# A change to a kernel

A Trainium2 kernel in raw Bass. Each change is traced through the code before it is run; then its result is given, and at the end why.

## The inputs

From the reference program:

~~~python
kernel_name = 'mk_xattn_ffn_d1_seqx_r4_1ec210'
~~~

The reference program's inputs, by name, type and shape:

~~~text
x: float32 [4, 512, 512]
ctx_512: float32 [4, 1601, 128]
L0_xattn_Wq: float32 [2048, 512]
L0_xattn_w_kc_q: float32 [16, 128, 384]
L0_xattn_w_kc_kv: float32 [16, 128, 128]
L0_xattn_W_qr: float32 [16, 384, 64]
L0_xattn_W_kr: float32 [16, 128, 64]
L0_xattn_Wo: float32 [512, 2048]
L0_ffn_router_w: float32 [512, 8]
L0_ffn_router_b: float32 [8]
L0_ffn_expert_w: float32 [8, 512, 512]
L0_ffn_expert_b: float32 [8, 512]
L0_ffn_proj_w: float32 [512, 512]
L0_ffn_proj_b: float32 [512]
L0_ffn_norm_w: float32 [512]
~~~

## The kernel

This version passes the check below. Parts that the changes do not touch are left out, as marked.

~~~python
from contextlib import ExitStack
import numpy as np
import concourse.bass as bass
from concourse import mybir
F32 = mybir.dt.float32
F32R = mybir.dt.float32r
U32 = mybir.dt.uint32
ACT = mybir.ActivationFunctionType
ALU = mybir.AluOpType
AX = mybir.AxisListType
P = 128
B, S, D = 4, 512, 512
L, C = 1601, 128
H, K, CQ, R = 16, 128, 384, 64
E = 8
LT = (L + P - 1) // P
LR = L - (LT - 1) * P
ST = S // P
KD = D // P
QT = CQ // P
CH = 402
CHUNKS = [(c * CH, min(CH, L + 1 - c * CH), min(CH, L - c * CH)) for c in range(4)]
GROUPS = [range(4 * g, min(4 * g + 4, LT)) for g in range(4)]
HW = S // 2
NT = B * ST
LN_EPS, RMS_EPS = 1e-5, 1e-6
# ... lines 27 to 32 stand in the diff
    def has(self, d):
        return self.h is None or 0 <= self.h + d < H
def heads_of(eng, b, step, first=True, last=True):
    n0 = b * H
    for h in (0, 1):
        step(Place(h, n0 + h, h % 2, stored=None if first else b))
    with eng.Fori(1, H // 2 - 1) as i:
        for p in (0, 1):
            step(Place(None, n0 + i * 2 + p, p))
    for h in range(H - 2, H + 1):
        step(Place(h, n0 + h, h % 2, next_batch=None if last else b + 1))
def batches(eng, step):
    step(0, True, False)
    with eng.Fori(1, B - 1) as b:
        step(b, False, False)
    step(B - 1, False, True)
def pairs(eng, step):
    for p in (0, 1):
        step(0, p, p, True)
    with eng.Fori(1, H // 2) as i:
        for p in (0, 1):
            step(i, p, i * 2 + p, False)
def build(nc, x, kv, w_first, w_fold, w_score, router_w, router_b, expert_w, expert_b, proj_w,
          proj_b, norm_w, rope_q, rope_k, iota, out):
    with ExitStack() as ctx:
        sem = lambda name: ctx.enter_context(nc.semaphore(name))
        x1_dram = nc.dram_tensor("x1_scratch", (P, NT, D), F32).ap()
        fold_g = nc.dram_tensor("g_scratch", (H, P, CQ), F32).ap()
        fold_o = nc.dram_tensor("wo_scratch", (H, P, D), F32).ap()
        folds_stored = sem("folds_stored")
        x1_stored = sem("x1_stored")
# ... lines 64 to 74 stand in the diff
    score_in = [sb(f"score_in{p}", [R, CQ + C]) for p in (0, 1)]
    fold_out = [sb(f"fold_out{p}", [P, CQ + D]) for p in (0, 1)]
    bank = [mem.enter_context(nc.psum_tensor(f"fold_ps{i}", [P, 512], F32)) for i in range(4)]
    loaded, made_g, made_o = [sem("fold_loaded0"), sem("fold_loaded1")], sem("made_g"), sem("made_o")
    copied_g, copied_o = sem("copied_g"), sem("copied_o")
    with nc.Block() as block:
        @block.sync
        def _(sp):
            def step(i, p, n, first):
                if p == 0 and not first:
                    sp.wait_ge(made_o, i * 2)
                sp.dma_start(fold_in[p][:], w_fold[bass.ds(n, 1)].rearrange("a p n -> (a p) n")).then_inc(loaded[p], 16)
                sp.dma_start(score_in[p][:], w_score[bass.ds(n, 1)].rearrange("a p n -> (a p) n")).then_inc(loaded[p], 16)
            pairs(sp, step)
        @block.tensor
        def _(pe):
            def step(i, p, n, first):
# ... lines 92 to 95 left out
                for m in range(QT):
                    mm = nc.tensor.matmul(bank[2 * p][:, m * P:(m + 1) * P], score_in[p][:, m * P:(m + 1) * P],
                                          score_in[p][:, CQ:CQ + C], start=True, stop=True)
                mm.then_inc(made_g, 1)
                nc.tensor.matmul(bank[2 * p + 1][:], fold_in[p][:, 0:C], fold_in[p][:, C:C + D],
# ... lines 101 to 103 left out
        def _(dve):
            def step(i, p, n, first):
# ... lines 106 to 108 left out
                nc.vector.tensor_copy(fold_out[p][:, 0:CQ], bank[2 * p][:, 0:CQ]).then_inc(copied_g, 1)
            pairs(dve, step)
        @block.scalar
        def _(act):
            def step(i, p, n, first):
# ... lines 114 to 116 left out
                nc.scalar.activation(fold_out[p][:, CQ:CQ + D], bank[2 * p + 1][:], ACT.Copy).then_inc(copied_o, 1)
                act.wait_ge(copied_o, n + 1)
                act.wait_ge(copied_g, n + 1)
                act.dma_start(fold_g[bass.ds(n, 1)].rearrange("a p n -> (a p) n"), fold_out[p][:, 0:CQ]).then_inc(folds_stored, 16)
# ... lines 121 to 153 stand in the diff
    sums = sb("sums", [P, 2, ST, 4])
    rsum = sb("rsum", [P, 1])
    recip = sb("recip", [P, 2, ST])
    stats = sb("stats", [P, ST, 6])
    mv = sb("mv", [P, ST, 2])
    var = sb("var", [P, ST])
    std = sb("std", [P, ST])
    rstd = sb("rstd", [P, ST])
    with ExitStack() as shared:
        sh = lambda name, shape: shared.enter_context(nc.sbuf_tensor(name, shape, F32))
        kv_r, kv_t = sh("kv_r", [P, LT, C]), sh("kv_t", [P, LT, C])
    eT = [pair(f"eT{f}", [P, LT, HW]) for f in (0, 1)]
    psum = lambda name, shape: mem.enter_context(nc.psum_tensor(name, shape, F32))
    score_bank = psum("score_bank", [P, 4, 512])
    turn_bank = [psum(f"turn_bank{i}", [P, 4, P]) for i in (0, 1)]
    ctx_bank = psum("ctx_bank", [P, S])
    item_bank = psum("item_bank", [P, 512])
    tables_in, kv_loaded, x_in = sem("tables_in"), sem("kv_loaded"), sem("x_in")
    rotary_in = sem("rotary_in")
    wq_loaded, wr_loaded, wo_loaded = sem("wq_loaded"), sem("wr_loaded"), sem("wo_loaded")
    ident_zero, ident_ready, pad_ready = sem("ident_zero"), sem("ident_ready"), sem("pad_ready")
    stat_made, var_ready, eps_added, std_ready, rstd_ready, xn_ready = (sem("stat_made"), sem("var_ready"),
        sem("eps_added"), sem("std_ready"), sem("rstd_ready"), sem("xn_ready"))
    kv_mult, kv_roped, kv_hi, kv_lo = sem("kv_mult"), sem("kv_roped"), sem("kv_hi"), sem("kv_lo")
    pro_turned, pro_hi, pro_lo = sem("pro_turned"), sem("pro_hi"), sem("pro_lo")
    wq_hi, wq_lo, wo_hi, wo_lo = sem("wq_hi"), sem("wq_lo"), sem("wo_hi"), sem("wo_lo")
    wr_hi, wr_lo = sem("wr_hi"), sem("wr_lo")
    scores_ready, max_part, nmax_ready = sem("scores_ready"), sem("max_part"), sem("nmax_ready")
    exp_done, sum_done, recip_done = sem("exp_done"), sem("sum_done"), sem("recip_done")
    e_turned, e_hi, e_lo = sem("e_turned"), sem("e_hi"), sem("e_lo")
    pv_done, ctx_hi, ctx_lo = sem("pv_done"), sem("ctx_hi"), sem("ctx_lo")
    qa_ready, qa_hi, qa_lo = sem("qa_ready"), sem("qa_hi"), sem("qa_lo")
    qb_ready, rope_mult, rope_sum = sem("qb_ready"), sem("rope_mult"), sem("rope_sum")
    rope_hi, rope_lo = sem("rope_hi"), sem("rope_lo")
    qc_ready, qc_hi, qc_lo = sem("qc_ready"), sem("qc_hi"), sem("qc_lo")
    op_ready, op_done = sem("op_ready"), sem("op_done")
    f32 = lambda ap: ap.bitcast(F32)
    with nc.Block() as block:
        @block.sync
        def _(sp):
            one = lambda t, h: t[bass.ds(h, 1)].rearrange("a p n -> (a p) n")
            def load_inputs(b, first):
                if not first:
                    sp.wait_ge(op_done, b * 64 - 60)
                sp.dma_start(x_next[:], x[bass.ds(b, 1)].rearrange("a (t p) d -> p (a t) d", p=P)).then_inc(x_in, 16)
                if first:
                    sp.dma_start(trig_k[:], rope_k).then_inc(rotary_in, 16)
                sp.wait_ge(pad_ready, b + 1)
                kv_b = kv[bass.ds(b, 1)]
                sp.dma_start(kv_in[:, 0:LT - 1, :], kv_b[:, 0:(LT - 1) * P].rearrange("a (t p) c -> p (a t) c", p=P)).then_inc(kv_loaded, 16)
                sp.dma_start(kv_in[0:LR, LT - 1, :], kv_b[:, (LT - 1) * P:L].rearrange("a p c -> (a p) c")).then_inc(kv_loaded, 16)
            def load_weights(b, first, last):
                def load_query(h, free):
                    if free is not None:
                        sp.wait_ge(wq_lo, free)
                    sp.dma_start(wq_in[:], one(w_first, h)[:, 0:D]).then_inc(wq_loaded, 16)
                def load_rotary(h, free):
                    if free is not None:
                        sp.wait_ge(wr_lo, free)
                    sp.dma_start(wr_in[:, 0:CQ], one(w_first, h)[:, D:WQ]).then_inc(wr_loaded, 16)
                    sp.dma_start(wr_in[:, CQ:2 * CQ], one(fold_g, h)).then_inc(wr_loaded, 16)
                def load_out(h, free):
                    if free is not None:
                        sp.wait_ge(wo_lo, free)
                    sp.dma_start(wo_in[:], one(fold_o, h)).then_inc(wo_loaded, 16)
                n0 = b * H
# ... lines 220 to 227 left out
                with sp.Fori(2, H - 2) as h:
# ... lines 229 to 231 left out
                load_rotary(H - 1, n0 + H - 1)
                load_out(H - 3, n0 + H - 3)
                load_out(H - 2, n0 + H - 2)
                if not last:
                    load_inputs(b + 1, False)
                load_out(H - 1, n0 + H - 1)
            load_inputs(0, True)
            sp.dma_start(cos_q[:], rope_q[0]).then_inc(tables_in, 16)
# ... lines 240 to 245 stand in the diff
            pool.wait_ge(ident_zero, 1)
            nc.gpsimd.affine_select(out=ident[:], in_=ident[:], compare_op=ALU.not_equal, fill=1.0, base=0,
                                    pattern=[[-1, P]], channel_multiplier=1).then_inc(ident_ready, 1)
            def low(out, full, high):
                return nc.gpsimd.tensor_tensor(out, full, f32(high), ALU.subtract)
            def first_low(n):
                pool.wait_ge(wq_hi, n + 1)
                low(wq[1][:], wq_in[:], wq[0][:]).then_inc(wq_lo, 1)
            def rotary_low(n):
                pool.wait_ge(wr_hi, n + 1)
                low(wr[1][:], wr_in[:], wr[0][:]).then_inc(wr_lo, 1)
            def rope(n, m):
                pool.wait_ge(rope_mult, n * 3 + max(2, m + 1))
                nc.gpsimd.tensor_tensor(straight[:, m, :], straight[:, m, :], turned_q[:, m, :], ALU.add).then_inc(rope_sum, 1)
            def rope_low(n, m):
                pool.wait_ge(rope_hi, n * 3 + (m + 1))
                low(qr[1][:, m, :], straight[:, m, :], qr[0][:, m, :]).then_inc(rope_lo, 1)
            def head(at):
# ... lines 264 to 266 left out
                if at.has(-1):
                    pool.wait_ge(wo_hi, n)
                    low(wo[1][:], wo_in[:], wo[0][:]).then_inc(wo_lo, 1)
                if at.has(2):
                    first_low(n + 2)
                if at.has(1):
                    rope(n + 1, 0)
                    rope(n + 1, 1)
                    rope_low(n + 1, 0)
                    rope_low(n + 1, 1)
                    rope(n + 1, 2)
                    rope_low(n + 1, 2)
            def batch(b, first, last):
                n0 = b * H
# ... lines 281 to 286 stand in the diff
        def _(pe):
            def split_product(out, w, xx, first, last):
                nc.tensor.matmul(out, w[0], xx[0], start=first, stop=False)
                nc.tensor.matmul(out, w[0], xx[1], start=False, stop=False)
                return nc.tensor.matmul(out, w[1], xx[0], start=False, stop=last)
            def chain_a(n, part):
                if part[0] == 0:
                    pe.wait_ge(wq_lo, n + 1)
                for k in part:
                    w = [t[:, k * P:(k + 1) * P] for t in wq]
                    mm = split_product(item_bank[:], w, [t[:, k, :] for t in xnT], k == 0, k == KD - 1)
                if part[-1] == KD - 1:
# ... lines 299 to 307 left out
            def chain_c(n):
                pe.wait_ge(rope_mult, n * 3 + 3)
                for m in range(QT):
                    if m != 1:
                        pe.wait_ge(rope_lo, n * 3 + max(2, m + 1))
                    w = [t[:, CQ + m * P:CQ + (m + 1) * P] for t in wr]
                    mm = split_product(item_bank[:], w, [t[:, m, :] for t in qr], m == 0, m == QT - 1)
                mm.then_inc(qc_ready, 1)
            def scores(at, t, c):
                lo, width, _ = CHUNKS[c]
                if t == 0 and c == 0:
                    pe.wait_ge(qc_lo, at.n + 1)
                if t > 0 or at.h != 0:
                    pe.wait_ge(exp_done, at.n * 16 + (4 * t + c - 3))
                q = [w[:, t * P:(t + 1) * P] for w in qc[at.p]]
                split_product(score_bank[:, c, 0:width], q, [k[:, lo:lo + width] for k in kvT], True, True).then_inc(scores_ready, 1)
            def turn(n, h, t, g, added=None):
                if g < 3:
                    last_key = min((GROUPS[g][-1] + 1) * P, L)
# ... lines 327 to 329 left out
                if added is not None:
                    pe.wait_ge(op_done, added)
                for i, lt in enumerate(GROUPS[g]):
                    rows = min(P, L - lt * P)
                    mm = nc.tensor.transpose(turn_bank[g % 2][0:rows, i, :], e32[t % 2][:, lt * P:lt * P + rows], ident[:])
                mm.then_inc(e_turned, 1)
            def context(n, half, part, first=False):
# ... lines 337 to 342 left out
                for lt in range(LT):
                    rows = min(P, L - lt * P)
                    mm = nc.tensor.matmul(out, kvl[kp][0:rows, lt, :], eT[half][ep][0:rows, lt, :],
                                          start=(part == 0 and lt == 0), stop=(part == 2 and lt == LT - 1))
                if part == 2:
                    mm.then_inc(pv_done, 1)
            def project(at, j):
# ... lines 350 to 359 left out
                split_product(out, [t[:, j * P:(j + 1) * P] for t in ctxT], [t[:] for t in wo], True, True).then_inc(op_ready, 1)
            def outputs_before(n, t, bank, any_before):
                before, heads = (t - 1, 1) if t > 0 else (ST - 1, 2)
                those = [j for j in range(ST) if OUT_STAGE[j] == before and j % 2 == bank]
                return n * 4 + (those[-1] + 1 - heads * 4) if those and any_before else None
            def head(at):
                n = at.n
                for t in range(ST):
                    for c in range(4):
# ... lines 369 to 372 left out
                        if t == 0 and at.has(-1):
                            turn(n - 1, None, ST - 1, c, outputs_before(n, 0, c, at.has(-2)))
                    if t == 0:
                        if at.has(-1):
                            context(n - 1, 0, 2)
                        if at.has(1):
                            chain_a(n + 1, range(0, KD))
# ... lines 380 to 405 left out
            def turn_inputs(b, first, g):
# ... lines 407 to 414 left out
                else:
                    if g == 4:
                        pe.wait_ge(kv_roped, b * 2 + 2)
                    for i, lt in enumerate(GROUPS[g - 4]):
                        mm = nc.tensor.transpose(turn_bank[g % 2][:, i, :], kv_r[:, lt, :], ident[:])
                mm.then_inc(pro_turned, 1)
            def batch(b, first, last):
                n0 = b * H
# ... lines 423 to 425 left out
                chain_a(n0, range(KD))
# ... lines 427 to 436 left out
        def _(act):
            def hi(out, in_):
                return nc.scalar.activation(out, in_, ACT.Copy)
            def chain_hi(n, m):
                act.wait_ge(rope_sum, n * 3 + (m + 1))
                hi(qr[0][:, m, :], straight[:, m, :]).then_inc(rope_hi, 1)
            def turn_hi(n, h, t, g):
# ... lines 444 to 448 left out
                hi(eT[half][0][0:rows, 4 * g:4 * g + k, (t % 2) * P:(t % 2 + 1) * P], turn_bank[g % 2][0:rows, 0:k, :]).then_inc(e_hi, 1)
            def query_weights_hi(n, first=False):
# ... lines 451 to 453 left out
                hi(wq[0][:], wq_in[:]).then_inc(wq_hi, 1)
            def rotary_weights_hi(n, first=False):
# ... lines 456 to 458 left out
                hi(wr[0][:], wr_in[:]).then_inc(wr_hi, 1)
            def context_hi(n, half):
                act.wait_ge(pv_done, n * 2 + (half + 1))
                cols = slice(half * HW, (half + 1) * HW)
                hi(ctxT[0][:, cols], ctx_bank[:, cols]).then_inc(ctx_hi, 1)
            def head(at):
                n = at.n
                for t in range(ST):
                    if t == 2 and at.has(-1):
                        context_hi(n - 1, 1)
                    for g in range(4):
                        if t > 0 and at.has(0):
                            turn_hi(n, at.h, t - 1, g)
                        if t == 0 and at.has(-1):
                            turn_hi(n - 1, None, ST - 1, g)
# ... lines 474 to 482 left out
                    if t == 0 and at.h == H and at.next_batch is not None:
                        norm_root(at.next_batch)
                    if t == 3 and at.has(1):
                        act.wait_ge(qc_ready, n + 2)
                        hi(qc[1 - at.p][0][:], item_bank[:]).then_inc(qc_hi, 1)
                    if at.has(0):
                        act.wait_ge(nmax_ready, n * 4 + (t + 1))
                        for c, (lo, _, width) in enumerate(CHUNKS):
                            nc.scalar.activation(e32[t % 2][:, lo:lo + width], score_bank[:, c, 0:width], ACT.Exp,
                                                 bias=nmax[:, at.p, t:t + 1],
                                                 accum_out=sums[:, at.p, t, c:c + 1]).then_inc(exp_done, 1)
                    if t == 0 and at.has(1):
                        act.wait_ge(qa_ready, n + 2)
                        hi(qk[0][:], item_bank[:]).then_inc(qa_hi, 1)
                    if t == 1 and at.has(-1):
# ... lines 498 to 500 left out
                        hi(wo[0][:], wo_in[:]).then_inc(wo_hi, 1)
# ... lines 502 to 506 left out
            def inputs_hi(b, g):
                act.wait_ge(pro_turned, b * 8 + (g + 1))
                if g < 4:
                    hi(xnT[0][:, :, g * P:(g + 1) * P], turn_bank[g % 2][:]).then_inc(pro_hi, 1)
                else:
                    k = len(GROUPS[g - 4])
                    lo = GROUPS[g - 4][0] * P
                    hi(kvT[0][:, lo:lo + k * P], turn_bank[g % 2][:, 0:k, :].rearrange("p k c -> p (k c)")).then_inc(pro_hi, 1)
            def batch(b, first, last):
                n0 = b * H
                query_weights_hi(n0, first)
                rotary_weights_hi(n0, first)
                if not first:
                    act.wait_ge(op_done, n0 * 4)
                    act.dma_start(x1_dram[:, bass.ds(b * ST - ST, ST), :], x1[:]).then_inc(x1_stored, 16)
                act.wait_ge(kv_mult, b * 3 + 3)
                for g in range(4):
                    inputs_hi(b, g)
                act.wait_ge(qa_ready, n0 + 1)
                hi(qk[0][:], item_bank[:]).then_inc(qa_hi, 1)
# ... lines 527 to 535 stand in the diff
                act.wait_ge(qc_ready, n0 + 1)
                hi(qc[0][0][:], item_bank[:]).then_inc(qc_hi, 1)
                act.wait_ge(kv_lo, b + 1)
                heads_of(act, b, head, first, last)
            norm_root(0)
            batches(act, batch)
            act.wait_ge(op_done, B * H * 4)
            act.dma_start(x1_dram[:, B * ST - ST:B * ST, :], x1[:]).then_inc(x1_stored, 16)
        @block.vector
        def _(dve):
            def low(out, full, high):
                return nc.vector.tensor_tensor(out, full, f32(high), ALU.subtract)
            def chain_rope(n, m, first=False):
                dve.wait_ge(qb_ready, n * 3 + (m + 1))
                if m == 0 and not first:
                    dve.wait_ge(rope_lo, n * 3)
                nc.vector.tensor_tensor(straight[:, m, :], item_bank[:], cos_q[:, m, :], ALU.mult)
# ... lines 553 to 557 left out
            def turn_lo(n, t, g):
# ... lines 559 to 562 left out
                low(eT[half][1][0:rows, 4 * g:4 * g + k, cols], turn_bank[g % 2][0:rows, 0:k, :],
# ... lines 564 to 569 left out
            def context_lo(n, half):
                dve.wait_ge(ctx_hi, n * 2 + (half + 1))
                cols = slice(half * HW, (half + 1) * HW)
                low(ctxT[1][:, cols], ctx_bank[:, cols], ctxT[0][:, cols]).then_inc(ctx_lo, 1)
            def add_output(n, p, j, first):
# ... lines 575 to 578 left out
                so_far = x_next if first else x1
                nc.vector.scalar_tensor_tensor(x1[:, j, :], out, recip[:, p, j:j + 1], so_far[:, j, :],
                                               ALU.mult, ALU.add).then_inc(op_done, 1)
            def norm_stats(b):
                dve.wait_ge(x_in, b * 16 + 16)
                for t in range(ST):
# ... lines 585 to 587 left out
                for t in range(ST):
# ... lines 589 to 591 left out
            def norm(b, t):
# ... lines 593 to 598 left out
                nc.vector.tensor_scalar(xn[t % 2][:], x_next[:, t, :], mv[:, t, 0:1], rstd[:, t:t + 1],
                                        ALU.subtract, ALU.mult).then_inc(xn_ready, 1)
            two = lambda ap: ap.rearrange("p t (f two) -> p t f two", two=2)
            hc, fc = C // 2, C // 4
            def trig(which, lo, hi):
                return trig_k[:, which, :, lo:hi].rearrange("p t (f o) -> p t f o", o=1).broadcast_to([P, LT, hi - lo, 2])
            def rope_keys_products(b, first):
                dve.wait_ge(kv_loaded, b * 32 + 32)
                if not first:
                    dve.wait_ge(pv_done, b * 2 * H - 1)
                nc.vector.tensor_tensor(two(kv_t[:, :, 0:hc]), two(kv_in[:, :, hc:C]), trig(1, 0, fc), ALU.mult).then_inc(kv_mult, 1)
                nc.vector.tensor_tensor(two(kv_t[:, :, hc:C]), two(kv_in[:, :, 0:hc]), trig(1, fc, hc), ALU.mult).then_inc(kv_mult, 1)
                nc.vector.tensor_tensor(two(kv_r[:]), two(kv_in[:]), trig(0, 0, hc), ALU.mult).then_inc(kv_mult, 1)
            def rope_keys_sums(b):
                dve.wait_ge(kv_mult, b * 3 + 3)
                nc.vector.tensor_tensor(kv_r[:, :, 0:hc], kv_r[:, :, 0:hc], kv_t[:, :, 0:hc], ALU.subtract).then_inc(kv_roped, 1)
                nc.vector.tensor_tensor(kv_r[:, :, hc:C], kv_r[:, :, hc:C], kv_t[:, :, hc:C], ALU.add).then_inc(kv_roped, 1)
            def head(at):
                n = at.n
                for t in range(ST):
                    if t == 2 and at.has(-1):
                        context_lo(n - 1, 1)
                    for c, (_, _, width) in enumerate(CHUNKS):
# ... lines 622 to 626 left out
                        if t == 0 and at.has(-1):
                            turn_lo(n - 1, ST - 1, c)
# ... lines 629 to 633 left out
                    if t == 0 and at.has(-1):
                        reciprocal(n - 1, 1 - at.p, ST - 1)
                    if t == 0:
                        if at.has(-1):
                            context_lo(n - 1, 0)
                        if at.has(1):
                            dve.wait_ge(qa_hi, n + 2)
                            low(qk[1][:], item_bank[:], qk[0][:]).then_inc(qa_lo, 1)
# ... lines 642 to 645 left out
                    if t == 2:
                        if at.has(1):
                            chain_rope(n + 1, 2)
                        if at.has(-1):
                            if at.h == 1 and at.stored is not None:
                                dve.wait_ge(x1_stored, at.stored * 16)
                            add_output(n - 1, 1 - at.p, 0, at.h == 1)
                            add_output(n - 1, 1 - at.p, 1, at.h == 1)
                    if t == 0 and at.h == H and at.next_batch is not None:
                        norm(at.next_batch, 0)
                        norm(at.next_batch, 1)
                        rope_keys_products(at.next_batch, False)
                    if t == 3:
                        if at.has(1):
                            dve.wait_ge(qc_hi, n + 2)
                            low(qc[1 - at.p][1][:], item_bank[:], qc[1 - at.p][0][:]).then_inc(qc_lo, 1)
                        if at.has(-1):
                            add_output(n - 1, 1 - at.p, 2, at.h == 1)
                            add_output(n - 1, 1 - at.p, 3, at.h == 1)
                    if t == 0 and at.h == H - 1 and at.next_batch is not None:
                        dve.wait_ge(qa_ready, n + 1)
# ... lines 667 to 674 stand in the diff
                dve.wait_ge(pro_hi, b * 8 + (g + 1))
                if g < 4:
                    low(xnT[1][:, :, g * P:(g + 1) * P], turn_bank[g % 2][:], xnT[0][:, :, g * P:(g + 1) * P]).then_inc(pro_lo, 1)
                else:
                    k = len(GROUPS[g - 4])
                    lo = GROUPS[g - 4][0] * P
                    low(kvT[1][:, lo:lo + k * P], turn_bank[g % 2][:, 0:k, :].rearrange("p k c -> p (k c)"),
                        kvT[0][:, lo:lo + k * P]).then_inc(pro_lo, 1)
# ... lines 683 to 697 stand in the diff
                low(qk[1][:], item_bank[:], qk[0][:]).then_inc(qa_lo, 1)
                inputs_low(b, 4)
                chain_rope(n0, 0, True)
                inputs_low(b, 5)
                chain_rope(n0, 1, True)
# ... lines 703 to 714 stand in the diff
                low(kvl[1][:], kv_r[:], kvl[0][:]).then_inc(kv_lo, 1)
                heads_of(dve, b, head, first, last)
            dve.wait_ge(ident_ready, 1)
            pad_keys()
            norm_stats(0)
            norm(0, 0)
# ... lines 721 to 741 stand in the diff
    small = sb("small", [P, 64])
    col = lambda i, n=1: small[:, i:i + n]
    stats, mv, var, std, rstd = col(0, 6), col(6, 2), col(8), col(9), col(10)
    ss, ms, rms, rrms = col(11), col(12), col(13), col(14)
    diff, ratio, den, w1, w2, idxf = col(15), col(16), col(17), col(18), col(19), col(20, 2)
    logits, top, hot1, hot2 = col(24, 8), col(32, 8), col(40, 8), col(48, 8)
    idx = sb("idx", [P, 8], U32)
    full_w = [sb(f"full_w{p}", [P, E]) for p in (0, 1)]
    psum = lambda name, shape: mem.enter_context(nc.psum_tensor(name, shape, F32))
# ... lines 751 to 790 stand in the diff
        def _(pool):
            nc.gpsimd.memset(ident[:], 0.0).then_inc(s["id_zero"], 1)
# ... lines 793 to 799 stand in the diff
            def store(n):
                pool.wait_ge(s["fin_ready"], n + 1)
                pool.wait_ge(s["res_in"], n * 16 + 16)
                nc.gpsimd.tensor_tensor(y[:], y[:], x_res[:], ALU.add).then_inc(s["out_ready"], 1)
# ... lines 804 to 806 left out
            nc.gpsimd.tensor_tensor(z_res[0][:], z[:], pb[:], ALU.add).then_inc(s["res_ready"], 1)
            pool.dma_start(x_res[:], x1_rows[:, 0, :]).then_inc(s["res_in"], 16)
            pool.wait_ge(s["z_ready"], 2)
            nc.gpsimd.tensor_tensor(z_res[1][:], z[:], pb[:], ALU.add).then_inc(s["res_ready"], 1)
            with pool.Fori(0, NT // 2 - 1) as i:
                for p in (0, 1):
                    n = i * 2 + p
                    store(n)
                    pool.dma_start(x_res[:], one(x1_rows, n + 1)).then_inc(s["res_in"], 16)
                    pool.wait_ge(s["z_ready"], n + 3)
                    nc.gpsimd.tensor_tensor(z_res[p][:], z[:], pb[:], ALU.add).then_inc(s["res_ready"], 1)
            store(NT - 2)
            pool.dma_start(x_res[:], x1_rows[:, NT - 1, :]).then_inc(s["res_in"], 16)
# ... lines 820 to 822 left out
        def _(pe):
# ... lines 824 to 827 left out
            def turn(bank, src, done):
                for k in range(KD):
                    mm = nc.tensor.transpose(bank[:, k, :], src[:, k * P:(k + 1) * P], ident[:])
                mm.then_inc(done, 1)
            def over_width(bank, w, x_of, done):
                for k in range(KD):
                    mm = split_product(bank, [t[:, k, :] for t in w], x_of(k), k == 0, k == KD - 1)
# ... lines 835 to 838 left out
            def route(n, p):
                pe.wait_ge(s["z_lo"], n + 1)
                over_width(router_bank[:, 0:E], zT[p], lambda k: [t[:, k, :] for t in rw], s["routed"])
            def tile(at):
                n, p = at.n, at.p
# ... lines 844 to 850 stand in the diff
                    if e == 2 and at.has(-1):
                        pe.wait_ge(s["comb_step"], n * E)
                        turn(comb_bank, comb[1 - p], s["comb_turned"])
                    if e == 3 and at.has(1):
# ... lines 855 to 861 stand in the diff
                        route(n + 1, 1 - p)
            pe.wait_ge(s["id_ready"], 1)
            turn_z(0)
            pe.wait_ge(s["rw_lo"], 1)
# ... lines 866 to 868 left out
        def _(act):
            def hi(out_ap, in_):
                return nc.scalar.activation(out_ap, in_, ACT.Copy)
# ... lines 872 to 874 left out
            def z_high(n, p):
                act.wait_ge(s["z_turned"], n + 1)
                hi(zT[p][0][:], z_bank[:]).then_inc(s["z_hi"], 1)
# ... lines 878 to 880 left out
            def tile(at):
                n, p = at.n, at.p
                for e in range(E):
# ... lines 884 to 889 stand in the diff
                    if e == 4 and at.has(1):
                        z_high(n + 1, 1 - p)
                    if e == 5 and at.has(-1):
# ... lines 893 to 895 left out
                        ratio_of(n + 1)
                    if e == 6 and at.has(-1):
                        act.wait_ge(s["ms_ready"], n)
# ... lines 899 to 921 stand in the diff
                nc.vector.bn_aggr(mv, stats).then_inc(s["z_mv"], 1)
                dve.wait_ge(s["z_mv"], n + 1)
                nc.vector.tensor_scalar(var, small[:, 7:8], LN_EPS, None, ALU.add).then_inc(s["z_var"], 1)
            def z_norm(n):
# ... lines 926 to 929 left out
                dve.wait_ge(s["res_ready"], n)
                nc.vector.tensor_scalar(z[:], x_norm[:], small[:, 6:7], rstd, ALU.subtract, ALU.mult).then_inc(s["z_ready"], 1)
            def z_low(n, p):
                dve.wait_ge(s["z_hi"], n + 1)
                low(zT[p][1][:], z_bank[:], zT[p][0][:]).then_inc(s["z_lo"], 1)
            def pick(n):
# ... lines 936 to 939 left out
                step(0, nc.vector.tensor_tensor(logits, router_bank[:, 0:E], rb[:], ALU.add))
# ... lines 941 to 945 left out
                nc.vector.tensor_scalar(hot1, lane[:], small[:, 20:21], None, ALU.is_equal)
                step(4, nc.vector.tensor_scalar(hot2, lane[:], small[:, 21:22], None, ALU.is_equal))
# ... lines 948 to 957 left out
            def combine(at, e):
                n, p = at.n, at.p
                dve.wait_ge(s["act_done"], n * E + (e + 1))
# ... lines 961 to 964 left out
                else:
                    dve.wait_ge(s["comb_step"], n * E + e)
                    nc.vector.scalar_tensor_tensor(comb[p][:], hid[e % 2][:], w, comb[p][:], ALU.mult, ALU.add).then_inc(s["comb_step"], 1)
            def tile(at):
                n, p = at.n, at.p
                for e in range(E):
                    if at.has(0):
                        dve.wait_ge(s["hid_ready"], n * E + (e + 1))
                        if at.h != 0 or e >= 2:
                            dve.wait_ge(s["comb_step"], n * E + (e - 1))
# ... lines 975 to 980 stand in the diff
                        dve.wait_ge(s["comb_hi"], n)
                        low(combT[1][:], comb_bank[:], combT[0][:]).then_inc(s["comb_lo"], 1)
                    if e == 4 and at.has(1):
                        z_low(n + 1, 1 - p)
                    if e == 5 and at.has(-1):
                        dve.wait_ge(s["projected"], n)
                        dve.wait_ge(s["res_ready"], n)
# ... lines 988 to 990 left out
                    if e == 6 and at.has(-1):
                        dve.wait_ge(s["squared"], n)
                        nc.vector.tensor_scalar(ms, ss, 1.0 / D, RMS_EPS, ALU.mult, ALU.add).then_inc(s["ms_ready"], 1)
# ... lines 994 to 999 left out
                    if e == 7 and at.has(-1):
                        dve.wait_ge(s["rms_ready"], n)
                        nc.vector.reciprocal(rrms, rms).then_inc(s["rrms_ready"], 1)
                        dve.wait_ge(s["rrms_ready"], n)
# ... lines 1004 to 1021 stand in the diff
    f = np.arange(length, dtype=np.float32)[:, None] * inv[None, :].astype(np.float32)
    return np.repeat(np.sin(f), 2, axis=-1), np.repeat(np.cos(f), 2, axis=-1)
def _layout(inputs):
    a = {k: np.asarray(v) for k, v in inputs.items()}
    order = np.r_[0:128, 192:320, 128:192, 320:384]
    wq = a["L0_xattn_Wq"].reshape(H, K, KD, P).transpose(0, 3, 2, 1).reshape(H, P, D)
    w_first = np.concatenate([wq, a["L0_xattn_w_kc_q"][:, :, order]], axis=2)
    wo = a["L0_xattn_Wo"].reshape(D, H, K).transpose(1, 2, 0)
    w_fold = np.concatenate([a["L0_xattn_w_kc_kv"], wo], axis=2)
    w_score = np.concatenate([a["L0_xattn_W_qr"][:, order, :].transpose(0, 2, 1),
                              a["L0_xattn_W_kr"].transpose(0, 2, 1)], axis=2)
    sin, cos = _rope(S, CQ)
    pack = lambda t: t.T.reshape(QT, P, S).transpose(1, 0, 2)
# ... lines 1035 to 1037 left out
    sin, cos = _rope(L, C)
    pad = lambda t: np.concatenate([t, np.zeros((LT * P - L, C // 2), np.float32)]).reshape(LT, P, C // 2).transpose(1, 0, 2)
    rope_k = np.stack([pad(cos[:, ::2]), pad(sin[:, ::2])], axis=1)
    ew = a["L0_ffn_expert_w"].reshape(E, KD, P, D).transpose(0, 2, 1, 3)
    pw = a["L0_ffn_proj_w"].reshape(KD, P, D).transpose(1, 0, 2)
    rw = a["L0_ffn_router_w"].reshape(KD, P, E).transpose(1, 0, 2)
    iota = np.broadcast_to(np.arange(E, dtype=np.float32), (P, E))
    return {"x": a["x"], "kv": a["ctx_512"], "w_first": w_first, "w_fold": w_fold, "w_score": w_score,
            "router_w": rw, "router_b": a["L0_ffn_router_b"], "expert_w": ew, "expert_b": a["L0_ffn_expert_b"],
            "proj_w": pw, "proj_b": a["L0_ffn_proj_b"], "norm_w": a["L0_ffn_norm_w"],
            "rope_q": rope_q.astype(np.float32), "rope_k": rope_k.astype(np.float32), "iota": iota}
def kernel(**inputs):
# ... lines 1050 to 1052 left out
    arrays = {f"in_{k}": np.ascontiguousarray(v) for k, v in _layout(inputs).items()}
    args = [nc.dram_tensor(k, v.shape, mybir.dt.from_np(v.dtype), kind="ExternalInput").ap()
            for k, v in arrays.items()]
    args.append(nc.dram_tensor("out_dram", (B, S, D), F32, kind="ExternalOutput").ap())
    build(nc, *args)
    return _run(nc, [arrays], core_ids=[0]).results[0]["out_dram"]
~~~

## The check

Each version is built for the chip and then run in the instruction-level simulator with its race detector on. The run must end, and the outputs must be finite and agree with the reference within bounds. A version can fail by a data race, a semaphore race, a deadlock, NaN or inf, wrong values, a read of memory that it has not written, or a refusal by the build. The simulator fills memory that was never written with NaN and refuses most reads of bytes that still belong to an earlier tile.

## Change 1, to the kernel above

~~~diff
--- before.py
+++ after.py
@@ -27,6 +27,8 @@
 WQ = D + CQ
 OUT_STAGE = (2, 2, 3, 3)
 AK = 2
+EARLY = {"ew": [P, E * KD, D], "eb": [P, E, D], "pb": [P, D], "nw": [P, D], "x_norm": [P, D],
+         "rw_in": [P, KD, E], "rb": [P, E], "lane": [P, E]}
 class Place:
     def __init__(self, h, n, p, stored=None, next_batch=None):
         self.h, self.n, self.p, self.stored, self.next_batch = h, n, p, stored, next_batch
@@ -64,11 +66,23 @@
         with ExitStack() as mem:
             fold_weights(nc, mem, sem, w_fold, w_score, fold_g, fold_o, folds_stored)
         with ExitStack() as mem:
+            early = {name: mem.enter_context(nc.sbuf_tensor("early_" + name, shape, F32))
+                     for name, shape in EARLY.items()}
+        everyone = lambda v: v.rearrange("(a n) -> a n", a=1).broadcast_to([P, v.shape[0]])
+        expert_inputs = [(early["x_norm"][:], x1_dram[:, 0, :]), (early["rw_in"][:], router_w),
+                         (early["lane"][:], iota), (early["rb"][:], everyone(router_b)),
+                         (early["pb"][:], everyone(proj_b)), (early["nw"][:], everyone(norm_w))]
+        for e in range(E):
+            expert_inputs.append((early["ew"][:, e * KD:(e + 1) * KD, :], expert_w[e]))
+            expert_inputs.append((early["eb"][:, e, :], everyone(expert_b[e])))
+        experts_in = sem("experts_in")
+        with ExitStack() as mem:
             attention(nc, mem, sem, x, kv, w_first, fold_g, fold_o, rope_q, rope_k, folds_stored,
-                      x1_dram, x1_stored)
+                      x1_dram, x1_stored, expert_inputs, experts_in)
         with ExitStack() as mem:
-            experts(nc, mem, sem, x1_dram, x1_stored, router_w, router_b, expert_w, expert_b,
-                    proj_w, proj_b, norm_w, iota, out)
+            kept = [mem.enter_context(nc.sbuf_tensor("kept_" + name, shape, F32R if name == "ew" else F32))
+                    for name, shape in EARLY.items()]
+            experts(nc, mem, sem, x1_dram, x1_stored, early, kept[0], experts_in, proj_w, out)
 def fold_weights(nc, mem, sem, w_fold, w_score, fold_g, fold_o, folds_stored):
     sb = lambda name, shape, dt=F32: mem.enter_context(nc.sbuf_tensor(name, shape, dt))
     fold_in = [sb(f"fold_in{p}", [P, C + D]) for p in (0, 1)]
@@ -121,33 +135,33 @@
                 act.dma_start(fold_o[bass.ds(n, 1)].rearrange("a p n -> (a p) n"), fold_out[p][:, CQ:CQ + D]).then_inc(folds_stored, 16)
             pairs(act, step)
 def attention(nc, mem, sem, x, kv, w_first, fold_g, fold_o, rope_q, rope_k, folds_stored, x1_dram,
-              x1_stored):
+              x1_stored, expert_inputs, experts_in):
     sb = lambda name, shape, dt=F32: mem.enter_context(nc.sbuf_tensor(name, shape, dt))
     pair = lambda name, shape: (sb(name + "_hi", shape, F32R), sb(name + "_lo", shape, F32R))
-    kvT = pair("kvT", [P, LT * P])
-    kvl = pair("kvl", [P, LT, C])
     with ExitStack() as shared:
         kv_in = shared.enter_context(nc.sbuf_tensor("kv_in", [P, LT, C], F32))
     xnT = pair("xnT", [P, KD, S])
     wq = pair("wq", [P, D])
     wr = pair("wr", [P, 2 * CQ])
-    wo = pair("wo", [P, D])
     qk = pair("qk", [P, S])
     qr = pair("qr", [P, QT, S])
-    qc = [pair(f"qc{p}", [P, S]) for p in (0, 1)]
-    ctxT = pair("ctxT", [P, S])
-    e32 = [sb(f"e32_{p}", [P, L + 1]) for p in (0, 1)]
-    x1 = sb("x1", [P, ST, D])
-    xn = [sb(f"xn{p}", [P, D]) for p in (0, 1)]
-    wq_in = sb("wq_in", [P, D])
-    wr_in = sb("wr_in", [P, 2 * CQ])
-    wo_in = sb("wo_in", [P, D])
     x_next = sb("x_next", [P, ST, D])
     trig_k = sb("trig_k", [P, 2, LT, C // 2])
     cos_q = sb("cos_q", [P, QT, S])
     sin_q = sb("sin_q", [P, QT, S])
     straight = sb("straight", [P, QT, S])
     turned_q = sb("turned_q", [P, QT, S])
+    xn = [sb(f"xn{p}", [P, D]) for p in (0, 1)]
+    wq_in = sb("wq_in", [P, D])
+    wr_in = sb("wr_in", [P, 2 * CQ])
+    kvT = pair("kvT", [P, LT * P])
+    kvl = pair("kvl", [P, LT, C])
+    wo = pair("wo", [P, D])
+    qc = [pair(f"qc{p}", [P, S]) for p in (0, 1)]
+    ctxT = pair("ctxT", [P, S])
+    e32 = [sb(f"e32_{p}", [P, L + 1]) for p in (0, 1)]
+    x1 = sb("x1", [P, ST, D])
+    wo_in = sb("wo_in", [P, D])
     ident = sb("ident", [P, P])
     mx = sb("mx", [P, 4])
     nmax = sb("nmax", [P, 2, ST])
@@ -240,6 +254,9 @@
             sp.dma_start(sin_q[:], rope_q[1]).then_inc(tables_in, 16)
             sp.wait_ge(folds_stored, 32 * H)
             batches(sp, load_weights)
+            sp.wait_ge(qc_lo, B * H)
+            for place, src in expert_inputs:
+                sp.dma_start(place, src).then_inc(experts_in, 16)
         @block.gpsimd
         def _(pool):
             nc.gpsimd.memset(ident[:], 0.0).then_inc(ident_zero, 1)
@@ -281,6 +298,8 @@
                 first_low(n0)
                 rotary_low(n0)
                 first_low(n0 + 1)
+                rope_low(n0, 0)
+                rope_low(n0, 1)
                 heads_of(pool, b, head)
             batches(pool, batch)
         @block.tensor
@@ -527,9 +546,9 @@
                 query_weights_hi(n0 + 1)
                 inputs_hi(b, 4)
                 inputs_hi(b, 5)
+                inputs_hi(b, 6)
                 chain_hi(n0, 0)
                 chain_hi(n0, 1)
-                inputs_hi(b, 6)
                 inputs_hi(b, 7)
                 chain_hi(n0, 2)
                 hi(kvl[0][:], kv_r[:]).then_inc(kv_hi, 1)
@@ -667,8 +686,6 @@
                         pad_keys()
                     if t == 3 and at.h == H - 1 and at.next_batch is not None:
                         norm_stats(at.next_batch)
-                    if t == 3 and at.h == H and at.next_batch is not None:
-                        rope_keys_sums(at.next_batch)
             def pad_keys():
                 nc.vector.tensor_tensor(kv_in[:, LT - 1, :], ident[:], ident[:], ALU.subtract).then_inc(pad_ready, 1)
             def inputs_low(b, g):
@@ -683,15 +700,13 @@
             def first_rope(n, m):
                 dve.wait_ge(rope_mult, n * 3 + max(2, m + 1))
                 nc.vector.tensor_tensor(straight[:, m, :], straight[:, m, :], turned_q[:, m, :], ALU.add).then_inc(rope_sum, 1)
-            def first_rope_low(n, m):
-                dve.wait_ge(rope_hi, n * 3 + (m + 1))
-                low(qr[1][:, m, :], straight[:, m, :], qr[0][:, m, :]).then_inc(rope_lo, 1)
             def batch(b, first, last):
                 n0 = b * H
                 for g in range(4):
                     inputs_low(b, g)
                     if g < 2:
                         norm(b, g + 2)
+                rope_keys_sums(b)
                 if first:
                     dve.wait_ge(tables_in, 32)
                 dve.wait_ge(qa_hi, n0 + 1)
@@ -703,12 +718,12 @@
                 first_rope(n0, 0)
                 first_rope(n0, 1)
                 inputs_low(b, 6)
-                first_rope_low(n0, 0)
                 chain_rope(n0, 2, True)
                 first_rope(n0, 2)
-                first_rope_low(n0, 1)
                 inputs_low(b, 7)
-                first_rope_low(n0, 2)
+                dve.wait_ge(rope_hi, n0 * 3 + 3)
+                dve.wait_ge(rope_lo, n0 * 3 + 2)
+                low(qr[1][:, 2, :], straight[:, 2, :], qr[0][:, 2, :]).then_inc(rope_lo, 1)
                 dve.wait_ge(qc_hi, n0 + 1)
                 low(qc[0][1][:], item_bank[:], qc[0][0][:]).then_inc(qc_lo, 1)
                 dve.wait_ge(kv_hi, b + 1)
@@ -721,21 +736,23 @@
             norm(0, 1)
             dve.wait_ge(rotary_in, 16)
             rope_keys_products(0, True)
-            rope_keys_sums(0)
             batches(dve, batch)
-def experts(nc, mem, sem, x1_dram, x1_stored, router_w, router_b, expert_w, expert_b, proj_w, proj_b,
-            norm_w, iota, out):
+def experts(nc, mem, sem, x1_dram, x1_stored, early, ew_lo, experts_in, proj_w, out):
     sb = lambda name, shape, dt=F32: mem.enter_context(nc.sbuf_tensor(name, shape, dt))
     pair = lambda name, shape: (sb(name + "_hi", shape, F32R), sb(name + "_lo", shape, F32R))
-    ew = pair("ew", [P, E * KD, D])
-    pw = pair("pw", [P, KD, D])
+    ew = (sb("ew_hi", [P, E * KD, D], F32R), ew_lo)
+    with ExitStack() as whole:
+        pw_in = whole.enter_context(nc.sbuf_tensor("pw_in", [P, KD, D], F32))
+    pw_lo = sb("pw_lo", [P, KD, D], F32R)
+    pw = (sb("pw_hi", [P, KD, D], F32R), pw_lo)
+    whole_weights = lambda e: pw_in[:] if e == E else early["ew"][:, e * KD:(e + 1) * KD, :]
+    split_weights = lambda e: tuple(w[:] for w in pw) if e == E else tuple(w[:, e * KD:(e + 1) * KD, :] for w in ew)
     rw = pair("rw", [P, KD, E])
     zT = [pair(f"zT{p}", [P, KD, P]) for p in (0, 1)]
     combT = pair("combT", [P, KD, P])
-    stage = [sb(f"stage{i}", [P, 2, D]) for i in (0, 1)]
-    eb, pb, nw, rb = sb("eb", [P, E, D]), sb("pb", [P, D]), sb("nw", [P, D]), sb("rb", [P, E])
-    rw_in, lane, ident = sb("rw_in", [P, KD, E]), sb("lane", [P, E]), sb("ident2", [P, P])
-    x_norm, x_res, z, y = sb("x_norm", [P, D]), sb("x_res", [P, D]), sb("z", [P, D]), sb("y", [P, D])
+    eb, pb, nw, rb, rw_in, lane, x_norm = (early[name] for name in ("eb", "pb", "nw", "rb", "rw_in", "lane", "x_norm"))
+    ident = sb("ident2", [P, P])
+    x_res, z, y = sb("x_res", [P, D]), sb("z", [P, D]), sb("y", [P, D])
     hid = [sb(f"hid{i}", [P, D]) for i in (0, 1)]
     z_res = [sb(f"z_res{p}", [P, D]) for p in (0, 1)]
     comb = [sb(f"comb{p}", [P, D]) for p in (0, 1)]
@@ -751,40 +768,23 @@
     hid_bank = [psum(f"hid_bank{i}", [P, D]) for i in range(4)]
     comb_bank, z_bank = psum("comb_bank", [P, KD, P]), psum("z_bank", [P, KD, P])
     proj_bank, router_bank = psum("proj_bank", [P, D]), psum("router_bank", [P, D])
-    names = """small_in stage_in0 stage_in1 w_hi w_lo rw_hi rw_lo xn_in res_in res_ready id_zero id_ready
+    names = """pw_in w_hi w_lo rw_hi rw_lo xn_in res_in res_ready id_zero id_ready
         z_stat z_mv z_var z_std z_rstd z_ready z_turned z_hi z_lo routed route_step diff_ready ratio_ready
         weights_ready hid_ready hid_added act_done comb_step comb_turned comb_hi comb_lo projected
         y_ready squared ms_ready rms_ready rrms_ready fin_ready out_ready out_stored""".split()
     s = {name: sem("x_" + name) for name in names}
-    PIECES = E * KD // 2 + KD // 2
-    piece = lambda t: (ew, t) if t < E * KD // 2 else (pw, t - E * KD // 2)
-    tile_of = lambda n: (n // ST, n % ST)
+    EARLY_DMAS = 16 * (6 + 2 * E)
     f32 = lambda ap: ap.bitcast(F32)
     with nc.Block() as block:
         @block.sync
         def _(sp):
-            everyone = lambda v: v.rearrange("(a n) -> a n", a=1).broadcast_to([P, v.shape[0]])
-            sp.dma_start(rw_in[:], router_w).then_inc(s["small_in"], 16)
-            sp.dma_start(lane[:], iota).then_inc(s["small_in"], 16)
-            sp.dma_start(rb[:], everyone(router_b)).then_inc(s["small_in"], 16)
-            sp.dma_start(pb[:], everyone(proj_b)).then_inc(s["small_in"], 16)
-            sp.dma_start(nw[:], everyone(norm_w)).then_inc(s["small_in"], 16)
-            for e in range(E):
-                sp.dma_start(eb[:, e, :], everyone(expert_b[e])).then_inc(s["small_in"], 16)
             x1_rows = x1_dram
             sp.wait_ge(x1_stored, 16 * B)
-            sp.dma_start(x_norm[:], x1_rows[:, 0, :]).then_inc(s["xn_in"], 16)
+            sp.dma_start(pw_in[:], proj_w).then_inc(s["pw_in"], 16)
             def load_norm(n):
                 sp.wait_ge(s["z_ready"], n)
                 sp.dma_start(x_norm[:], x1_rows[:, bass.ds(n, 1)].rearrange("p a d -> p (a d)")).then_inc(s["xn_in"], 16)
-            for t in range(PIECES):
-                if t == 2:
-                    load_norm(1)
-                if t >= 2:
-                    sp.wait_ge(s["w_lo"], t - 1)
-                src = expert_w[t // 2, :, (t % 2) * 2:(t % 2) * 2 + 2, :] if t < E * KD // 2 else \
-                    proj_w[:, (t - E * KD // 2) * 2:(t - E * KD // 2) * 2 + 2, :]
-                sp.dma_start(stage[t % 2][:], src).then_inc(s[f"stage_in{t % 2}"], 16)
+            load_norm(1)
             with sp.Fori(2, NT) as n:
                 load_norm(n)
         @block.gpsimd
@@ -793,7 +793,7 @@
             pool.wait_ge(s["id_zero"], 1)
             nc.gpsimd.affine_select(out=ident[:], in_=ident[:], compare_op=ALU.not_equal, fill=1.0, base=0,
                                     pattern=[[-1, P]], channel_multiplier=1).then_inc(s["id_ready"], 1)
-            pool.wait_ge(s["small_in"], 16 * (5 + E))
+            pool.wait_ge(experts_in, EARLY_DMAS)
             x1_rows = x1_dram
             out_rows = out.rearrange("b s d -> (b s) d").rearrange("(n p) d -> p n d", p=P)
             one = lambda v, n: v[:, bass.ds(n, 1)].rearrange("p a d -> p (a d)")
@@ -844,7 +844,7 @@
                 for e in range(E):
                     if at.has(0):
                         if at.h == 0:
-                            pe.wait_ge(s["w_lo"], 2 * e + 2)
+                            pe.wait_ge(s["w_lo"], e + 1)
                         if at.h != 0 or e >= 4:
                             pe.wait_ge(s["hid_added"], n * E + (e - 3))
                         over_width(hid_bank[e % 4][:], zT[p], lambda k: [t[:, e * KD + k, :] for t in ew], s["hid_ready"])
@@ -855,7 +855,7 @@
                         turn_z(n + 1)
                     if e == 4 and at.has(-1):
                         if at.h == 1:
-                            pe.wait_ge(s["w_lo"], PIECES)
+                            pe.wait_ge(s["w_lo"], E + 1)
                         pe.wait_ge(s["comb_lo"], n)
                         over_width(proj_bank[:], combT, lambda k: [t[:, k, :] for t in pw], s["projected"])
                     if e == 5 and at.has(1):
@@ -884,6 +884,8 @@
                     if at.has(0):
                         act.wait_ge(s["hid_added"], n * E + (e + 1))
                         nc.scalar.activation(hid[e % 2][:], hid[e % 2][:], ACT.Silu).then_inc(s["act_done"], 1)
+                        if at.h == 0 and e + 3 <= E:
+                            weights_high(e + 3)
                     if e == 2 and at.has(-1):
                         act.wait_ge(s["comb_turned"], n)
                         hi(combT[0][:], comb_bank[:]).then_inc(s["comb_hi"], 1)
@@ -899,23 +901,29 @@
                         nc.scalar.activation(rms, ms, ACT.Sqrt).then_inc(s["rms_ready"], 1)
                     if e == 6 and at.has(2):
                         z_root(n + 2)
-            act.wait_ge(s["small_in"], 16 * (5 + E))
+            def weights_high(e):
+                if e == 0:
+                    act.wait_ge(experts_in, EARLY_DMAS)
+                if e == E:
+                    act.wait_ge(s["pw_in"], 16)
+                hi(split_weights(e)[0], whole_weights(e)).then_inc(s["w_hi"], 1)
+            act.wait_ge(experts_in, EARLY_DMAS)
             hi(rw[0][:], rw_in[:]).then_inc(s["rw_hi"], 1)
             z_root(0)
             z_high(0, 0)
+            weights_high(0)
+            weights_high(1)
             z_root(1)
             ratio_of(0)
-            for t in range(PIECES):
-                w, r = piece(t)
-                act.wait_ge(s[f"stage_in{t % 2}"], 16 * (t // 2 + 1))
-                hi(w[0][:, 2 * r:2 * r + 2, :], stage[t % 2][:]).then_inc(s["w_hi"], 1)
+            weights_high(2)
             heads_of(act, 0, tile)
         @block.vector
         def _(dve):
             def low(out_ap, full, high):
                 return nc.vector.tensor_tensor(out_ap, full, f32(high), ALU.subtract)
             def z_stats(n):
-                dve.wait_ge(s["xn_in"], n * 16 + 16)
+                if not (isinstance(n, int) and n == 0):
+                    dve.wait_ge(s["xn_in"], n * 16)
                 nc.vector.bn_stats(stats, x_norm[:]).then_inc(s["z_stat"], 1)
                 dve.wait_ge(s["z_stat"], n + 1)
                 nc.vector.memset(col(56), 0.0)
@@ -975,6 +983,8 @@
                         nc.vector.tensor_tensor(hid[e % 2][:], hid_bank[e % 4][:], eb[:, e, :], ALU.add).then_inc(s["hid_added"], 1)
                         if e >= 1:
                             combine(at, e - 1)
+                        if at.h == 0 and e + 2 <= E:
+                            weights_low(e + 2)
                     if e == 2 and at.has(1):
                         z_norm(n + 1)
                     if e == 2 and at.has(-1):
@@ -1004,18 +1014,19 @@
                         nc.vector.scalar_tensor_tensor(y[:], y[:], rrms, nw[:], ALU.mult, ALU.mult).then_inc(s["fin_ready"], 1)
                 if at.has(0):
                     combine(at, E - 1)
+            def weights_low(e):
+                dve.wait_ge(s["w_hi"], e + 1)
+                low(split_weights(e)[1], whole_weights(e), split_weights(e)[0]).then_inc(s["w_lo"], 1)
             dve.wait_ge(s["rw_hi"], 1)
             low(rw[1][:], rw_in[:], rw[0][:]).then_inc(s["rw_lo"], 1)
             z_stats(0)
             z_norm(0)
             z_low(0, 0)
+            weights_low(0)
             z_stats(1)
             pick(0)
             weigh(0, 0)
-            for t in range(PIECES):
-                w, r = piece(t)
-                dve.wait_ge(s["w_hi"], t + 1)
-                low(w[1][:, 2 * r:2 * r + 2, :], stage[t % 2][:], w[0][:, 2 * r:2 * r + 2, :]).then_inc(s["w_lo"], 1)
+            weights_low(1)
             heads_of(dve, 0, tile)
 def _rope(length, dim):
     inv = np.float32(1.0) / np.float32(10000.0) ** (np.arange(0, dim, 2, dtype=np.float32) / np.float32(dim))
~~~

### Trace

1. Hunks in order.
- EARLY: eight shapes. `build`: allocates `early_*` and closes its stack, lists 22 DMAs, adds `experts_in`, allocates `kept_*` first in the expert phase.
- `attention`: SBUF order changes. The tail of `sp` waits `qc_lo` and issues the 22 loads.
- Pool batch gains `rope_low(n0, 0)` and `rope_low(n0, 1)`. ACT moves `inputs_hi(b, 6)` earlier. DVE moves `rope_keys_sums` and keeps only the m=2 low.
- `experts`: `ew_lo` and `pw_lo` are placed over the whole weights. The stage buffers go. `w_hi`/`w_lo` are now counted per expert and once for the projection (9 each), and `xn_in` loses its first load.

2. Which attention buffers lie under `early_*`? Bytes per partition: ew 65536, eb 16384, pb, nw and x_norm 6144, rw_in/rb/lane 192, so 88256. The attention order is xnT 16384 (kv_in, 6656, lies inside it), wq 20480, wr 26624, qk 30720, qr 43008, x_next 51200, trig_k 57856, cos_q 64000, sin_q 70144, straight 76288, turned_q 82432, xn 86528, wq_in 88576. The loads end inside `wq_in`; `wr_in` and `kvT` onward stay clear.

3. Space. Attention: 88576, + wr_in 3072, kvT and kvl 26624, wo 4096, qc 8192, ctxT 4096, e32 12816, x1 8192, wo_in 2048, small tensors 900, eT 53248 = 211860 by shapes against about 208 KiB. The set is the same as before, only reordered. Experts: 88256 + ew_hi 65536 + pw 16384 + rw 256 + zT 8192 + combT 4096 + ident 512 + x_res/z/y 6144 + hid, z_res, comb 12288 + 352 = 202016. Both fit.

4. Is every reader under the loads finished at `sp.wait_ge(qc_lo, B * H)`? `qc_lo` gains one in each batch opening and 15 in heads with `has(1)`: 64 in all, so only the last increment meets it. That low waits `qc_hi`, which follows `qc_ready` of `chain_c(63)`. The chain has consumed qr, wr, qk, xnT and wq. `straight` and `turned_q` were read by Pool and ACT before `rope_lo`, on which `chain_c` waits. `wq_in` was read before `wq_lo`, on which `chain_a` waits. cos_q, sin_q and trig_k reads are earlier DVE work, as is the last `x_next` read (`at.h == 1`). No further input load exists since `if not last` guards it. The printed lines leave no later user.

5. The first `x_norm` is read from `x1_dram[:, 0, :]` before SP waits on `x1_stored`. Is batch 0 stored? DVE waits `x1_stored, at.stored * 16` at head 1 of batches 1 to 3, hence 48 by batch 3, and `qc_lo` 64 is a later DVE increment. Row 0 has landed.

6. Full count: 6 + 2*8 = 22 DMAs, 352 = `EARLY_DMAS`. The Trainium skill's DMA page says only the full increment means all data landed; ACT and Pool wait on all 352. DVE gets it through `rw_hi`. Every early tensor therefore has an ordered first read.

7. Dropping the first `xn_in` loses a path: `z_ready` 1 no longer implies `x1_stored` 64. Could the last x1 store still be reading `x1` when expert code overwrites it? x1 starts at about 147500 (91648+26624+4096+8192+4096+12816) and ends at about 155700; it meets ew_hi expert 7 (145600..153792) and `pw_in` (153792..161984). `pw_in` follows SP's `x1_stored` wait. `weights_high(7)` runs at e=4 after `hid_added` 5, which follows DVE's `z_stats(1)`, which waits `xn_in` 16, issued by SP after that wait. Ordered. Pool's `x_res` row 12 comes after `fin_ready` of tile 11, later still.

8. Does `load_norm` still match? `load_norm(1)` gives 16; `z_stats(1)` waits 16, `z_stats(n)` waits 16n. The load waits `z_ready` n, meaning tile n-1 was read by `z_norm`.

9. In-place weights. `kept` follows EARLY order, so `kept_ew` starts where `early_ew` does and has the same shape. ACT reads the whole, increments `w_hi`, then DVE subtracts from the same address into it after `w_hi, e + 1`. Exact overlap on a two-input fp32 op: the skill's VectorE page gives it the 1x mode, so the split-halves hazard does not apply. `pw_lo` likewise covers `pw_in`.

10. Expert counters and deadlock. ACT: 0, 1, 2 before tiles, then e+3 for e=0..5, ending with 8 (waits `pw_in`). DVE: 0, 1, then e+2 for e=0..6. Tile 0, e=0: PE needs `w_lo` 1, DVE adds, then weights_low(2) needs `w_hi` 3, already issued. e=1: weights_low(3) needs `w_hi` 4, placed after silu 0. e=6: needs `w_hi` 9, placed after silu 5. PE at e needs e+1, given at DVE step e-2. At head 1 PE waits 9. The prologue: `weights_low(0)` needs ACT past `z_high(0, 0)`, whose transpose follows `z_norm(0)`. `ratio_of(0)` follows `z_root(1)`, fed by `z_stats(1)`, with `pick(0)` next. No cycle.

11. Rope lows. Pool's two wait `rope_hi` n0*3+1 and +2. DVE's third waits `rope_lo` n0*3+2, so its increment follows Pool's. Pool's next `rope(n0+1, 0)` needs `rope_mult` of n0+1, made later on DVE after its own `rope_lo` wait (`m == 0`). Single order on the semaphore. WAR on qr lo: `rope_hi` stems from DVE work issued after `qc_hi` of head n0-1, hence after that `chain_c`. `chain_c` m=0 waits +2, covering m=1.

12. Could Pool's new waits hang? They need `first_low(n0 + 1)`, hence ACT's `query_weights_hi(n0 + 1)`, printed ahead of `inputs_hi(b, 4)`. ACT now needs transpose 6 before `chain_hi(n0, 0)`. The PE batch lines are left out, but the old DVE order placed `inputs_low(b, 6)` before every first-head `rope_lo`, so transpose 6 cannot lie behind `chain_c`. `first_rope` needs only `rope_mult`. No loop closes.

13. `rope_keys_sums(b)` moves after `inputs_low(b, 3)`. PE waits `kv_roped, b * 2 + 2` at g=4, and `chain_a` before it does not need the sums. The `kv_mult` wait travels inside the function. ACT's `kvl` high comes after `inputs_hi(b, 7)`, so after the sums.

14. Weighing. The riskiest access is the 22 loads over live attention buffers; it is closed by `sp.wait_ge(qc_lo, B * H)` with 88256 below 88576. The next is ew_hi over a still-storing x1, closed by `xn_in` through SP's `x1_stored` wait. No fault stands in the printed lines; the forecast is that the version passes.

Verdict before the run: it passes the check (chance of passing: 83 in 100).

### Result

The version passed the check.

## Why change 1 passed

A near version failed with a data race:

~~~text
RaceCondition: Single-core race (core 0)
WRITE(pw_in) without proper synchronization with prior op READ(x1) that updates x1_stored to 64, but this WRITE only waited on x1_stored >= 48. Both are SDMA packets (numbered per (queue, engine) ring, over the whole run, in the order their producers registered them): prior is packets on HWDGE queue of Activation (qActDynamicHW) engines 0,1,2,3,4,5,6,7,8,9,10,11,12,13,14,15 (#35 on engine 0); current is packets on HWDGE queue of SP (qSPDynamicHW) engines 0,1,2,3,4,5,6,7,8,9,10,11,12,13,14,15 (#325 on engine 0): different DMA queues, and nothing but a waited semaphore orders packets across queu [cut]
[cut]
~~~

From that version to this one:

~~~diff
--- before.py
+++ after.py
@@ -780,6 +780,6 @@
         def _(sp):
             x1_rows = x1_dram
+            sp.wait_ge(x1_stored, 16 * B)
             sp.dma_start(pw_in[:], proj_w).then_inc(s["pw_in"], 16)
-            sp.wait_ge(x1_stored, 16 * B)
             def load_norm(n):
                 sp.wait_ge(s["z_ready"], n)
~~~

The easiest place to break was the reuse of attention memory while the last `x1` store is still reading it. Counting the printed shapes, `x1` occupies about bytes 147500 to 155700 of each partition, and `pw_in` occupies 153792 to 161984, so they share about 1900 bytes.

ACT issues that store after `op_done, B * H * 4`; its completion takes `x1_stored` from 48 to 64. What SP already knows reaches only 48: it waits `qc_lo, B * H`, and DVE waited `x1_stored, at.stored * 16` at head 1 of the last batch.

In this version `sp.wait_ge(x1_stored, 16 * B)` stands before `sp.dma_start(pw_in[:], proj_w)`, so the write waits for the full 64. The near version has the same two lines the other way round, and its message names the pair: WRITE(pw_in) against READ(x1), which "only waited on x1_stored >= 48". The deciding rule is in the message and in the Trainium skill's DMA page: different queues are ordered only by a waited completion semaphore.

The same wait covers `ew_hi` of expert 7 (145600 to 153792). ACT writes it after `hid_added` 5, behind `z_stats(1)`, which needs `load_norm(1)`, issued after the wait. The early loads end at 88256, short of `x1`.

On a chip. No chip run of this version is shown, and a pass in the simulator leaves that open.

The trace in hindsight. The forecast was right. Step 7 decided it: it computed both ranges and closed the overlap with "`pw_in` follows SP's `x1_stored` wait", the very line whose place the near version changes. Recounted, the sums 88256, 211860, 202016 and 352 hold, and so do the nine weight counts (eight experts and the projection). Step 14 ranks the 22 early loads as the riskiest access; the near run shows a fault at `pw_in`, which step 7 had closed. Steps 12 and 13 rest on an inferred order of PE batch lines that are left out; the pass settles in the simulator that no hang arises there.

To carry over. When a later phase's buffers are laid over an earlier phase's, add up the byte ranges and check that each DMA into the overlap is issued after a wait on the full completion count of any DMA still reading there, since a lower count reached through other waits does not cover the last one.
